# A change to a kernel

A Trainium2 kernel in raw Bass. Each change is traced through the code before it is run; then its result is given, and at the end why.

## The inputs

From the reference program:

~~~python
kernel_name = 'mk_gnn_ffn_d2_gnn_r16_70a71f'
~~~

The reference program's inputs, by name, type and shape:

~~~text
x: float32 [6250, 256]
src: int32 [100000]
dst: int32 [100000]
edge_attr_64: float32 [100000, 64]
L0_gnn_u: float32 [64, 128]
L0_gnn_W1: float32 [448, 512]
L0_gnn_b1: float32 [512]
L0_gnn_W2: float32 [512, 256]
L0_gnn_b2: float32 [256]
L0_ffn_Wr: float32 [256, 8]
L0_ffn_br: float32 [8]
L0_ffn_W1: float32 [8, 256, 512]
L0_ffn_b1: float32 [8, 512]
L0_ffn_W2: float32 [8, 512, 256]
L0_ffn_b2: float32 [8, 256]
L0_ffn_gamma: float32 [256]
L0_ffn_beta: float32 [256]
L1_gnn_W: float32 [256, 256]
L1_ffn_gate_w: float32 [256, 8]
L1_ffn_gate_b: float32 [8]
L1_ffn_w1: float32 [8, 256, 1024]
L1_ffn_b1: float32 [8, 1024]
L1_ffn_w2: float32 [8, 1024, 256]
L1_ffn_b2: float32 [8, 256]
~~~

## The kernel

This version passes the check below. Parts that the changes do not touch are left out, as marked.

~~~python
import concourse.bass as bass
from concourse import mybir
from contextlib import ExitStack
NODES, EDGES, D, DE, DG = 6250, 100000, 256, 64, 128
P = 125
T, ET = NODES // P, EDGES // P
GT = 2
G, N = T // GT, GT * P
EB = 10
B = ET // EB
K = 5
HID0, HID1, HID2 = 512, 512, 1024
E, CAP = 8, 977
# ... lines 14 to 42 left out
assert GA * NK >= KD
FARM = 131072.0
WN = 96
# ... lines 46 to 51 stand in the diff
NV = 4
NS = 4
FAR = 65536.0
# ... lines 55 to 68 left out
class Steps:
    def __init__(self, sem=None):
        self.sem, self.base, self.k = sem, 0, 0
    def up(self):
        self.k += 1
        return 1
    def value(self):
        return self.base + self.k
def in_turns(eng, steps, body, total, head, tail, unit, first=0):
    per = 0
    for g in range(first, first + head):
        had = steps.value()
        body(g)
        per = steps.value() - had
    start = steps.value()
    with eng.Fori((first + head) // unit, (total - tail) // unit) as i:
        for s in range(unit):
            g = i * unit + s
            steps.base, steps.k = start + (g - first - head) * per, 0
            body(g, s)
            assert steps.k == per
    steps.base, steps.k = start + (total - tail - first - head) * per, 0
    for g in range(total - tail, total):
        body(g)
# ... lines 93 to 99 left out
def build(nc, a, out):
# ... lines 101 to 103 left out
    with ctx:
        def sb(name, shape, dt=f32):
            return ctx.enter_context(nc.sbuf_tensor(name, shape, dt))
        def sem(name):
            return ctx.enter_context(nc.semaphore(name))
# ... lines 109 to 125 left out
        big = area("big", [128, T * D])
# ... lines 127 to 131 left out
        xh = sb("xh", [P, 2, GT, D])
        xTg = area("xTg", [128, 2, 2, N])
        yb = sb("yb", [P, 2, GT, D])
        wk_area = sb("wk", [P, 2 * GT * D])
        wk = wk_area[:, :].rearrange("p (s t d) -> p s t d", s=2, t=GT)
        ends = area("ends", [128, 2 * 8 * N])
        KEPT = 3 * ET
# ... lines 139 to 143 left out
        ident = sb("ident", [128, 128])
        before = sb("before", [P, P])
        ones_all = sb("ones", [128, P])
# ... lines 147 to 161 left out
        stat = sb("stat", [P, 2, GT, 6])
# ... lines 163 to 169 left out
        stat5 = sb("stat5", [P, 5, 6])
        mv5 = sb("mv5", [P, 5, 2])
        mv1 = sb("mv1", [P, T, 2])
# ... lines 173 to 176 left out
        dis = sb("dis", [P, T])
# ... lines 178 to 193 left out
        gw = sb("gw", [128, 2, E])
# ... lines 195 to 197 left out
        ps = ctx.enter_context(nc.psum_tensor("ps", [128, 8, 512], f32))
# ... lines 199 to 202 left out
        S, o = cut(big, P, o, 2 * EB * P)
# ... lines 204 to 206 left out
        S = S.rearrange("p (s t q) -> p s t q", s=2, t=EB)
# ... lines 208 to 280 left out
        acc = big[0:P, 0:T * D].rearrange("p (t d) -> p t d", t=T)
        accT = big[:, 0:2 * NB].rearrange("p (c n) -> p c n", c=2)
# ... lines 283 to 294 left out
        hT_flat = hT[:, :, :, :].rearrange("p s m n -> p (s m n)")
        h_in_r = over("h_in_r", "hT", 0, [128, 3, 2, D])
        dst_sel, o = cut(hT_flat, BR, 3 * 2 * D, 2 * 720)
        dst_sel = dst_sel.bitcast(bf16).rearrange("p (s q) -> p s q", s=2)
        kept_dst, o = cut(hT_flat, BR, o, KS)
        at_words, o = cut(hT_flat, 1, o, NHB)
        at_words = at_words.bitcast(i32)
        range_words, o = cut(hT_flat, 1, o, len(RANGES) + 1)
        range_words = range_words.bitcast(i32)
        assert o <= 4000
        kept_lo = xTg[:, :, :, :].rearrange("p a c n -> p (a c n)")[:, 0:KS]
        idx4 = idx_a[:, :, :].rearrange("p s (j k) -> p (s j) k", j=2)
        tab_in = ends[:, 2800:2800 + 2 * ND * TB + ND]
# ... lines 308 to 310 left out
        lo_hot, o = cut(big, P, 0, 2 * EB * P)
        hi_hot, o = cut(big, P, o, 2 * EB * E * ST)
        lo_hot = lo_hot.rearrange("p (s t q) -> p s t q", s=2, t=EB)
        hi_hot = hi_hot.rearrange("p (s t q) -> p s t q", s=2, t=EB)
        slot_token, slot_none, slot_from, slot_to = (wk_area[0:P, k * E * ST:(k + 1) * E * ST] for k in range(4))
        slot_from, slot_to = slot_from.bitcast(u32), slot_to.bitcast(u32)
        gate = big[0:P, 8240:8240 + 10 * T * E].rearrange("p (k q) -> p k q", k=10)
# ... lines 318 to 323 stand in the diff
        XE = -(-2 * ST * XW // 8) * 8
        assert XE + 2 * HID2 + 8 * D <= 8240
        xe = big[0:P, 0:2 * ST * XW].rearrange("p (s t d) -> p s t d", s=2, t=ST)
# ... lines 327 to 331 left out
        w1_hi = [over("w1_hi0", "x", 7000, [128, 2, HID2]), over("w1_hi1", "big", XE, [128, 2, HID2])]
        w2_hi = [over("w2_hi0", "x", 7000 + 2 * HID2, [128, 8, D]), over("w2_hi1", "big", XE + 2 * HID2, [128, 8, D])]
        w1_lo = over("w1_lo", "mid", 0, [128, 2, 2, HID2])
        w2_lo = over("w2_lo", "mid", 4096, [128, 2, 8, D])
        xT_hi = over("xT_hi", "xTg", 0, [128, 2, 2, N])
# ... lines 337 to 348 left out
        s_dve, s_pool = sem("dve_steps"), sem("pool_steps")
# ... lines 350 to 378 left out
        s_onto, s_offs, s_gk, s_pair, s_acc = sem("window_select_set"), sem("window_offsets_set"), [sem(f"half_block_gathered{i}") for i in range(4)], sem("window_sums_in_psum"), sem("window_sums_added")
        s_idx = sem("step_indices_set")
# ... lines 381 to 387 stand in the diff
        s_xe, s_wE = [sem(f"slot_rows_in{i}") for i in range(2)], [sem(f"wE_in{i}") for i in range(2)]
        s_t5, s_t5hi, s_t5lo = sem("slots_T_in_psum"), sem("slots_T_hi"), sem("slots_T_lo")
# ... lines 390 to 398 left out
        s_accT, ACCT = s_cmm, G
        s_upd, UPD = s_h0, 4 * G
        s_hplo, HPLO = s_h1, 2 * G
        s_endk, ENDK = s_raw, 32
        s_tabs, TABS = s_t1, G
# ... lines 404 to 418 left out
        def _(sp):
            steps = Steps()
# ... lines 421 to 466 left out
            sp.dma_start(ends_kept, ends[0:P, 0:KEPT]).then_inc(s_kept, 16)
# ... lines 468 to 484 left out
            def store_h(g, s=None):
                if isinstance(g, int) and g == G - 2:
                    sp.wait_ge(s_oB, G)
                    sp.dma_start(ends[0:P, 0:KEPT], ends_kept).then_inc(s_back, 16)
# ... lines 489 to 532 left out
            def store_x3(g, s=None):
                s = g % 2 if s is None else s
                n = bass.ds(g * GT, GT)
                sp.wait_ge(s_upd, UPD + g + 1)
# ... lines 537 to 546 left out
            sp.wait_ge(s_upd, UPD + 1)
# ... lines 548 to 566 left out
        def _(act):
# ... lines 568 to 572 left out
            def low_column(b):
# ... lines 574 to 581 left out
                act.activation(to_row[k], pos[:, n], ACT.Copy).then_inc(s_col, 1)
# ... lines 583 to 597 left out
            act.dma_start(gw[:, :, :], a["L1_ffn_gate_w"].rearrange("(c p) e -> p c e", p=128)).then_inc(s_cst, 16)
# ... lines 599 to 611 left out
            def T0_copy(g, s):
                act.wait_ge(s_t0, g + 1)
                act.activation(xTg[:, s], ps[:, s, 0:2 * N].rearrange("p (c n) -> p c n", c=2), ACT.Copy).then_inc(s_t0e, 1)
# ... lines 615 to 640 left out
            def place_kept(c, part):
# ... lines 642 to 645 left out
                with act.Fori(*KEEP_PARTS[part]) as h:
                    first = act.value_load(first_words[0:1, bass.ds(c * TB + h, 1)], min_val=0, max_val=KD - CAPS[c])
                    first = nc.s_assert_within(first, 0, KD - CAPS[c], skip_runtime_bounds_check_because="a bucket starts at a tile of its chunk")
                    act.activation(to[:, :, bass.ds(h, 1), o_:o_ + CAPS[c]].rearrange("p c a k -> p c (a k)"), keep[:, :, bass.ds(first, CAPS[c])], ACT.Copy).then_inc(s_kset, 1)
# ... lines 650 to 661 left out
            def aT_copy(g, s):
                act.wait_ge(s_aT, g + 1)
                act.activation(aT[:, s], ps[0:DE, 6, s * N:(s + 1) * N], ACT.Copy).then_inc(s_aTe, 1)
# ... lines 665 to 697 left out
            def x_hi(g, s):
                if not (isinstance(g, int) and g < 2):
                    act.wait_ge(s_hB, g * 4 - 4)
                act.activation(xB_hi[:, s], xnT[:, :, bass.ds(g * N, N)], ACT.Copy).then_inc(s_xhi, 1)
            def T2_copy(g, s):
                act.wait_ge(s_t2, g + 1)
                act.activation(xTg[:, s], ps[:, 0, 0:2 * N].rearrange("p (c n) -> p c n", c=2), ACT.Copy).then_inc(s_t2e, 1)
# ... lines 705 to 713 left out
            def hidden0(g, s):
                def hi(i):
                    act.wait_ge(s_hBe, g * 4 + (i + 1))
                    act.activation(h_hi[:, s, 2 * i:2 * i + 2, :], h0_whole[:, s, 2 * i:2 * i + 2, :], ACT.Copy).then_inc(s_hBhi, 1)
# ... lines 718 to 751 left out
            for k in range(2):
                h = slice(k * HID1, (k + 1) * HID1)
                act.activation(wB1_hi[:, :, h], wB1[:, :, h], ACT.Copy).then_inc(s_wBhi, 1)
            x_hi(0, 0)
            for k in range(2):
                h = slice(4 * k, 4 * k + 4)
                act.activation(wB2_hi[:, h, :], wB2[:, h, :], ACT.Copy, scale=wcol[:, k:k + 1]).then_inc(s_wBhi, 1)
# ... lines 759 to 761 left out
            in_turns(act, steps, ffn0, G, 4, 3, 2)
# ... lines 763 to 765 left out
            def sources(hb, slot, gathers):
                if not (isinstance(hb, int) and hb < 4):
                    act.wait_ge(s_gk[slot], gathers * (16 * HW))
                act.activation(idx4[:, slot, :], src_f[:, bass.ds((HB0 + hb) * HW, HW)], ACT.Copy).then_inc(s_idx, 1)
# ... lines 770 to 777 left out
            def adjacency_copy(r, q, i):
                w, s = RANGES[r][0], q % 2
                act.wait_ge(s_adj, ADJ + q + 12 * i + 1)
# ... lines 781 to 790 stand in the diff
                    if not (isinstance(hb, int) and hb >= NHB):
                        select_nodes(hb, (m + 2) % 4)
            def in_order_copies():
# ... lines 794 to 800 left out
            def msg_copy(b, s=None):
                s = b % 2 if s is None else s
                act.wait_ge(s_mmm, b + 1)
                if not (isinstance(b, int) and b < 2):
# ... lines 805 to 814 stand in the diff
                for k in range(K):
                    for c in range(8):
# ... lines 817 to 827 stand in the diff
                act.activation(weight_piece(k, w1_hi[es], w2_hi[es]), weight_piece(k, w1E[:, es], w2E[:, es]), ACT.Copy).then_inc(s_whi, 1)
            def T5_hi(q, s):
                act.wait_ge(s_t5, q + 1)
                act.activation(xT_hi[:, s], ps[:, s, 0:2 * N].rearrange("p (c n) -> p c n", c=2), ACT.Copy).then_inc(s_t5hi, 1)
            def hidden5(q, s, es):
                fixed = isinstance(q, int)
                def hi(i):
                    act.wait_ge(s_h5e, q * 4 + (i + 1))
                    act.activation(h_hi[:, s, 2 * i:2 * i + 2, :], h_whole[:, 2 * i:2 * i + 2, :], ACT.Copy).then_inc(s_hhi, 1)
# ... lines 837 to 848 left out
            def expert(e, es=None):
                last = isinstance(e, int) and e == E - 1
                es = e % 2 if es is None else es
# ... lines 852 to 872 left out
        def _(pool):
            steps = Steps()
            nc.gpsimd.memset(ident[:, :], 0.0).then_inc(s_pool, steps.up())
            nc.gpsimd.memset(not_first[:, :], 0.0).then_inc(s_pool, steps.up())
            nc.gpsimd.memset(before[:, :], 0.0).then_inc(s_pool, steps.up())
            nc.gpsimd.memset(ones_all[:, :], 1.0).then_inc(s_pool, steps.up())
# ... lines 879 to 922 left out
            nc.gpsimd.tensor_tensor(dis[:, :], deg[:, :], neg_half[:, :], ALU.pow).then_inc(s_pool, steps.up())
            pool.wait_ge(s_pool, steps.value())
            nc.gpsimd.tensor_tensor(dis[:, :], dis[:, :], has[:, :], ALU.mult).then_inc(s_dis, 1)
# ... lines 926 to 929 left out
            def hidden0_lo(g, s, quarters):
                for i in quarters:
                    m = slice(2 * i, 2 * i + 2)
                    pool.wait_ge(s_hBhi, g * 4 + (i + 1))
                    nc.gpsimd.tensor_tensor(h0_lo[:, s, m, :], h0_whole[:, s, m, :], h_hi[:, s, m, :].bitcast(f32), ALU.subtract).then_inc(s_hBlo, 1)
            def h_lo_part(g):
                pool.wait_ge(s_hrow, g + 1)
                nc.gpsimd.tensor_tensor(h_part_r[:, :, 1], h_row, h_part_r[:, :, 0].bitcast(f32), ALU.subtract).then_inc(s_hplo, 1)
# ... lines 938 to 991 left out
            def hidden_lo(q, s):
                if not (isinstance(q, int) and q < 2):
                    pool.wait_ge(s_o5, q - 1)
                for i in range(4):
                    m = slice(2 * i, 2 * i + 2)
                    pool.wait_ge(s_hhi, q * 4 + (i + 1))
                    nc.gpsimd.tensor_tensor(h_lo[:, s, m, :], h_whole[:, m, :], h_hi[:, s, m, :].bitcast(f32), ALU.subtract).then_inc(s_hlo, 1)
# ... lines 999 to 1037 left out
        def _(dve):
            v = nc.vector
            st = Steps(s_dve)
            unsorted = Steps(s_dvf)
            def settle(c=st):
                dve.wait_ge(c.sem, c.value())
            def settle_fixed():
                settle()
                dve.nop(nofuse=True)
# ... lines 1047 to 1062 left out
            def positions(c):
# ... lines 1064 to 1067 left out
                total, full, rest, tiles, rows, starts = (bk_one[:, i:i + 1] for i in range(6))
# ... lines 1069 to 1091 left out
                v.tensor_tensor(bk_cnt, bk_ends[:, 1:TB + 1], bk_ends[:, 0:TB], ALU.subtract).then_inc(s_hist, 1)
# ... lines 1093 to 1101 left out
                v.scalar_tensor_tensor(tiles, rest, 0.0, full, ALU.is_gt, ALU.add).then_inc(s_dve, st.up())
                settle()
                v.tensor_scalar(rows, tiles, float(BR), None, ALU.mult).then_inc(s_hist, 1)
                dve.wait_ge(s_histp, 3 * c + 2)
                base = ps[0:P, 5, 64:64 + TB]
                v.scalar_tensor_tensor(base, ps[0:P, 5, 0:TB], -1.0 - FAR, bk_ends[:, 0:TB], ALU.add, ALU.subtract).then_inc(s_dve, st.up())
# ... lines 1108 to 1110 left out
                v.tensor_tensor(count, count, base.unsqueeze(2).to_broadcast([P, TB, n]), ALU.add).then_inc(s_dve, st.up())
# ... lines 1112 to 1143 left out
            v.tensor_scalar(step_off[:, 0:1], step_off[:, 0:1], 512.0 - PB * CW, float(CW), ALU.mult, ALU.add).then_inc(s_dve, st.up())
            settle()
            v.tensor_scalar(step_off[0:1, 0:1], step_off[0:1, 0:1], 0.0, None, ALU.mult).then_inc(s_dve, st.up())
# ... lines 1147 to 1163 stand in the diff
            for c in range(4, len(CB)):
                positions(c)
            dve.wait_ge(s_raw, 32)
# ... lines 1167 to 1172 left out
            for c in range(ND):
                b_ = EB * CFIRST[FIRST_OF[c]]
                v.tensor_scalar(windows[:, 2 * CFIRST[c]:2 * (CLAST[c] + 1)], dst_f[0:1, b_:b_ + 1].to_broadcast([1, 2 * CB[c]]),
# ... lines 1176 to 1185 left out
            v.tensor_tensor(not_dst.rearrange("p (b k) -> p b k", k=HW), ps[0:P, 3, 0:2 * B].unsqueeze(2).to_broadcast([P, 2 * B, HW]),
                            dst_f.rearrange("p (b k) -> p b k", k=HW), ALU.subtract).then_inc(s_dve, st.up())
# ... lines 1188 to 1195 left out
            def count_hot(q, s):
# ... lines 1197 to 1199 left out
                v.tensor_tensor(ohh[:, s], hi_near.unsqueeze(1).to_broadcast([P, CT, T]),
                                hi[:, n].unsqueeze(2).to_broadcast([P, CT, T]), ALU.is_equal).then_inc(s_dve, st.up())
                v.tensor_tensor(ohl[:, s], lo_near[0:P, 0:P].unsqueeze(1).to_broadcast([P, CT, P]),
                                lo[:, n].unsqueeze(2).to_broadcast([P, CT, P]), ALU.is_equal).then_inc(s_csel, 1)
# ... lines 1204 to 1216 left out
            v.tensor_scalar(in_order[:, :], ps[0:1, 4, 16:17], bk_ge[0:1, 250:251], float(EDGES), ALU.subtract, ALU.is_equal).then_inc(s_sched, 1)
# ... lines 1218 to 1222 left out
            def sorted_hot(g, s=None, kept=True):
# ... lines 1224 to 1229 left out
                v.tensor_tensor(node_hot[:, s % 2], lo_near.unsqueeze(1).to_broadcast([BR, GA, BR]),
                                rows2[:, s, :, CW:CW + 1].to_broadcast([BR, GA, BR]), ALU.is_equal).then_inc(s_hot2, 1)
# ... lines 1232 to 1245 left out
            def rows_to_add(s, col, rows, done, c=st):
                v.tensor_tensor(SL, S[:, s], not_first[:, :].unsqueeze(1).to_broadcast([P, EB, P]), ALU.mult).then_inc(c.sem, c.up())
# ... lines 1248 to 1265 left out
            def ln_stats(rows, s, stat_, mv_, var_, ready, meanwhile=None):
                dve.nop(nofuse=True)
                for t in range(GT):
                    v.bn_stats(stat_[:, s, t, :], rows(t)).then_inc(s_dve, st.up())
# ... lines 1270 to 1272 left out
                for t in range(GT):
                    v.bn_aggr(mv_[:, s, t, :], stat_[:, s, t, :]).then_inc(s_dve, st.up())
# ... lines 1275 to 1291 left out
            def mlp(g, s=None):
# ... lines 1293 to 1298 left out
                xs = x[:, bass.ds(g * GT, GT), :]
                dve.wait_ge(s_o0, g + 1)
                v.tensor_tensor(yb[:, s], ps[0:P, 4 + s, :].rearrange("p (t d) -> p t d", t=GT),
                                b2A[:, :].unsqueeze(1).to_broadcast([P, GT, D]), ALU.add).then_inc(s_o0e, 1)
                dve.wait_ge(s_o0e, g + 1)
                v.tensor_tensor(xs, xs, yb[:, s], ALU.add).then_inc(s_dve, st.up())
# ... lines 1305 to 1307 left out
                v.tensor_copy(mv1[:, bass.ds(g * GT, GT), :], mv2[:, s]).then_inc(s_dve, st.up())
# ... lines 1309 to 1313 left out
            v.scalar_tensor_tensor(ln1_bias[:, :], mv1[:, :, 0:1].rearrange("p t a -> p (t a)"), -1.0, rstd1[:, :], ALU.mult, ALU.mult).then_inc(s_lnb, 1)
# ... lines 1315 to 1321 left out
            def less_max(dst, src_, n):
                v.tensor_reduce(rt[:, 9, 6:7], src_, AX, ALU.max).then_inc(s_dve, st.up())
                settle()
                v.tensor_scalar(dst, src_, rt[:, 9, 6:7], None, ALU.subtract).then_inc(s_e1, 1)
# ... lines 1326 to 1346 left out
            v.tensor_scalar(rt[:, 10, 0:2], rt[:, 13, 0:2], rt[:, 13, 0:1], None, ALU.subtract).then_inc(s_e1, 1)
# ... lines 1348 to 1356 left out
            def x_lo(g, s):
                dve.wait_ge(s_xhi, g + 1)
                v.tensor_tensor(xB_lo[:, s], xnT[:, :, bass.ds(g * N, N)], xB_hi[:, s].bitcast(f32), ALU.subtract).then_inc(s_xlo, 1)
            for k in range(2):
                h = slice(k * HID1, (k + 1) * HID1)
                dve.wait_ge(s_wBhi, k + 1)
                v.tensor_tensor(wB1_lo[:, :, h], wB1[:, :, h], wB1_hi[:, :, h].bitcast(f32), ALU.subtract).then_inc(s_wBlo, 1)
            x_lo(0, 0)
            for k in range(2):
                h = slice(4 * k, 4 * k + 4)
                dve.wait_ge(s_wBhi, k + 3)
                v.scalar_tensor_tensor(wB2_lo[:, h, :], wB2[:, h, :], wcol[:, k:k + 1], wB2_hi[:, h, :].bitcast(f32), ALU.mult, ALU.subtract).then_inc(s_wBlo, 1)
            x_lo(1, 1)
            x_lo(2, 0)
            def ffn0(g, s=None):
                fixed = isinstance(g, int)
                s = g % 2 if s is None else s
                xs = x[:, bass.ds(g * GT, GT), :]
# ... lines 1375 to 1386 left out
                v.tensor_tensor(xs, xs, wide(beta), ALU.add).then_inc(s_dve, st.up())
# ... lines 1388 to 1402 left out
                for t in range(GT):
                    i_ = v.tensor_scalar(xh[:, s, t, :], x[:, bass.ds(g * GT + t, 1), :].rearrange("p a d -> p (a d)"),
                                         mv2[:, s, t, 0:1], rstd2[:, s, t:t + 1], ALU.subtract, ALU.mult)
                i_.then_inc(s_x2, 1)
            in_turns(dve, st, ffn0, G, 2, 3, 2)
            def add_window(hb, s):
                word = dve.value_load(at_words[0:1, bass.ds(hb, 1)], min_val=0, max_val=NODES)
                word = nc.s_assert_within(word, 0, NODES, skip_runtime_bounds_check_because="a window starts at a node")
                rows = accT[:, :, bass.ds(word, WN)]
# ... lines 1412 to 1415 left out
            def add_range(r):
                w = RANGES[r][0]
                word = dve.value_load(range_words[0:1, r:r + 1], min_val=0, max_val=NB - w)
                word = nc.s_assert_within(word, 0, NB - w, skip_runtime_bounds_check_because="a range is set to end at NB at most")
                dve.wait_ge(s_prod, PROD + (r + 1) * TB)
                dve.wait_ge(s_acc, 16 * (r + 1) - (r < len(RANGES) - 1))
                for c in range(2):
                    rows = accT[:, c, bass.ds(word, w)]
# ... lines 1424 to 1426 left out
            def select_edges(r, h, q, i):
# ... lines 1428 to 1431 left out
                v.tensor_tensor(node_sel[:, s, 0:n, :], near[:, 0:BR].unsqueeze(1).to_broadcast([BR, n, BR]),
                                kept_lo[:, bass.ds(h * n + KEPT_AT[r], n)].unsqueeze(2).to_broadcast([BR, n, BR]), ALU.is_equal)
                v.tensor_tensor(dst_sel[:, s, 0:n * w].rearrange("p (k w) -> p k w", w=w), near[:, 0:w].unsqueeze(1).to_broadcast([BR, n, w]),
                                dst_rel[:, bass.ds(h * n + REL_AT[r], n)].unsqueeze(2).to_broadcast([BR, n, w]), ALU.is_equal).then_inc(s_dsel2, 1)
# ... lines 1436 to 1442 left out
            sorted_ = Steps(s_tabs)
            sorted_.base = TABS
# ... lines 1445 to 1450 stand in the diff
                    v.tensor_scalar(range_words[0:1, r:r + 1], base[0:1, :], float(off), None, ALU.add).then_inc(s_tabs, sorted_.up())
                    v.tensor_scalar(less_base[:, r:r + 1], base, -1.0, -(FARM + off + 1.0), ALU.mult, ALU.add).then_inc(s_tabs, sorted_.up())
                for k, (r, c) in enumerate(MADD):
                    v.tensor_tensor(to_rel[k], tab_in[:, c * TB:(c + 1) * TB].unsqueeze(2).to_broadcast([BR, TB, CAPS[c]]),
                                    iota_f[:, 0:CAPS[c]].unsqueeze(1).to_broadcast([BR, TB, CAPS[c]]), ALU.is_gt).then_inc(s_tabs, sorted_.up())
                settle(sorted_)
                for k, (r, c) in enumerate(MADD):
                    v.tensor_scalar(to_rel[k], to_rel[k], FARM, less_base[:, r:r + 1], ALU.mult, ALU.add).then_inc(s_tabs, sorted_.up())
                settle(sorted_)
                for k, (r, c) in enumerate(MADD):
                    o_ = sum(CAPS[j] for j in RANGES[r][1] if j < c)
                    n = STEP_TILES[r]
                    v.tensor_tensor(dst_rel[:, REL_AT[r]:REL_AT[r] + TB * n].rearrange("p (h k) -> p h k", h=TB)[:, :, o_:o_ + CAPS[c]],
                                    kept_dst[:, KEPT_AT[r]:KEPT_AT[r] + TB * n].rearrange("p (h k) -> p h k", h=TB)[:, :, o_:o_ + CAPS[c]],
                                    to_rel[k], ALU.add).then_inc(s_tabs, sorted_.up())
                settle(sorted_)
                for r in range(len(RANGES)):
                    select_edges(r, 0, r * TB, 0)
                    if r:
                        add_range(r - 1)
# ... lines 1471 to 1484 stand in the diff
                    xs = x[:, n, :].rearrange("p a d -> p (a d)")
                    i_ = v.scalar_tensor_tensor(xs, acc[:, n, :].rearrange("p a d -> p (a d)"), dis[:, n], xs, ALU.mult, ALU.add)
                i_.then_inc(s_upd, 1)
            def msg_select(b, s, turn):
                c = unsorted
# ... lines 1490 to 1496 left out
                v.tensor_tensor(S[:, s], rowb[:, s], col.unsqueeze(2).to_broadcast([P, EB, P]), ALU.is_equal).then_inc(c.sem, c.up())
                settle(c)
                rows_to_add(s, col, idx_b[:, s, :], s_dsel, c)
            def sum_tables(g, s, turn):
                c = unsorted
                dve.wait_ge(s_drow[s], turn * (16 * K) + 16 * (B // 2))
                for k in range(1, K):
                    o_ = acc[:, bass.ds(g * GT, GT), :] if k == K - 1 else yb[:, s]
                    v.tensor_tensor(o_, tab[:, s, 0] if k == 1 else yb[:, s], tab[:, s, k], ALU.add).then_inc(
# ... lines 1506 to 1510 left out
            v.memset(big[:, 0:2 * NB], 0.0).then_inc(s_dve, st.up())
            settle()
# ... lines 1513 to 1519 stand in the diff
                by_turns(msg_select, (0, B), unsorted)
                by_turns(sum_tables, (0, G - 1), unsorted)
# ... lines 1522 to 1529 stand in the diff
                v.tensor_tensor(o_, i0, i1, op).then_inc(s_dve, st.up())
                settle()
# ... lines 1532 to 1536 left out
                settle()
            def per_token(k):
                return g50[:, k, :].unsqueeze(2).to_broadcast([P, T, E])
# ... lines 1540 to 1549 stand in the diff
            red(g50[:, 0, :], gate3[:, 0], ALU.max)
            v.tensor_tensor(gate3[:, 1], gate3[:, 0], per_token(0), ALU.subtract).then_inc(s_gate, 1)
            dve.wait_ge(s_e1x, 4)
            red(g50[:, 1, :], gate3[:, 1], ALU.add)
            red(g50[:, 2, :], gate3[:, 1], ALU.max)
# ... lines 1555 to 1557 left out
            tt(gate3[:, 2], gate3[:, 1], per_token(2), ALU.is_ge)
            ts(gate3[:, 3], gate3[:, 2], -float(E), float(E), ALU.mult, ALU.add)
            tt(gate3[:, 4], gate3[:, 3], per_expert(e_iota[:, :]), ALU.add)
            red(g50[:, 4, :], gate3[:, 4], ALU.min)
            v.tensor_tensor(gate3[:, 5], per_expert(e_iota[:, :]), per_token(4), ALU.is_equal).then_inc(s_gate, 1)
            dve.wait_ge(s_grk, 1)
            v.tensor_copy(gate[:, 6, :], ps[0:P, 2, 0:T * E]).then_inc(s_dve, st.up())
            v.tensor_copy(gate[:, 7, :], ps[0:P, 3, 0:T * E]).then_inc(s_dve, st.up())
            v.memset(gate[:, 8, :], 1.0).then_inc(s_dve, st.up())
            settle()
            for e in range(E):
                v.tensor_tensor_scan(gate3[:, 9, :, e], gate3[:, 8, :, e], gate3[:, 7, :, e], 0.0, ALU.mult, ALU.add).then_inc(s_dve, st.up())
            settle()
            tt(gate3[:, 9], gate3[:, 9], gate3[:, 7], ALU.subtract)
            tt(gate3[:, 9], gate3[:, 9], gate3[:, 6], ALU.add)
            tt(gate3[:, 9], gate3[:, 9], gate3[:, 5], ALU.mult)
            red(g50[:, 5, :], gate3[:, 9], ALU.add)
            ts(g50[:, 6, :], g50[:, 5, :], float(CAP), None, ALU.is_lt)
            ts(tile_end, e_iota[:, :], float(P), None, ALU.mult)
            tt(gate3[:, 9], g50[:, 5, :].unsqueeze(2).to_broadcast([P, T, ST]), tile_end.unsqueeze(1).to_broadcast([P, T, ST]), ALU.is_ge)
            red(g50[:, 7, :], gate3[:, 9], ALU.add)
# ... lines 1579 to 1582 left out
            tt(g50[:, 11, :], g50[:, 9, :], g50[:, 6, :], ALU.mult)
            v.tensor_scalar(g50[:, 12, :], n_iota[:, :], 1.0, None, ALU.add).then_inc(s_gate, 1)
            dve.wait_ge(s_gate, 4)
            for c in range(T // EB):
# ... lines 1587 to 1590 left out
                v.tensor_tensor(hi_, lo_iota[:, 1:1 + E * ST].unsqueeze(1).to_broadcast([P, EB, E * ST]),
                                g50[:, 11, n].unsqueeze(2).to_broadcast([P, EB, E * ST]), ALU.is_equal).then_inc(s_dve, st.up())
                v.tensor_tensor(lo_, lo_iota[:, 0:P].unsqueeze(1).to_broadcast([P, EB, P]),
                                g50[:, 10, n].unsqueeze(2).to_broadcast([P, EB, P]), ALU.is_equal).then_inc(s_dve, st.up())
                settle()
                v.tensor_tensor(hi_, hi_, g50[:, 12, n].unsqueeze(2).to_broadcast([P, EB, E * ST]), ALU.mult).then_inc(s_hot, 1)
# ... lines 1597 to 1603 left out
            def split_weights(e, es, k):
                piece = weight_piece(k, w1E[:, es], w2E[:, es])
                dve.wait_ge(s_whi, e * 4 + (k + 1))
                v.tensor_tensor(weight_piece(k, w1_lo[:, es], w2_lo[:, es]), piece, weight_piece(k, w1_hi[es], w2_hi[es]).bitcast(f32),
                                ALU.subtract).then_inc(s_wlo, 1)
            def T5_lo(q, s):
                dve.wait_ge(s_t5hi, q + 1)
                v.tensor_tensor(xT_lo[:, s], ps[:, s, 0:2 * N].rearrange("p (c n) -> p c n", c=2), xT_hi[:, s].bitcast(f32), ALU.subtract).then_inc(s_t5lo, 1)
# ... lines 1612 to 1618 left out
            def expert_out(e, es=None):
                fixed = isinstance(e, int)
                es = e % 2 if es is None else es
                for j in range(QE):
# ... lines 1623 to 1641 left out
                    v.tensor_tensor(r[:, 0], ps[0:P, 4 + s, :].rearrange("p (t d) -> p t d", t=GT),
                                    b2E[:, es, :].unsqueeze(1).to_broadcast([P, GT, D]), ALU.add).then_inc(s_dve, st.up())
# ... lines 1644 to 1673 left out
        def _(pe):
            steps = Steps()
            mm, tr = nc.tensor.matmul, nc.tensor.transpose
# ... lines 1677 to 1697 left out
            mm(ps[:, 3, 0:2 * B], ones[0:1, 0:1].to_broadcast([1, 128]), windows[:, :], start=True, stop=True).then_inc(s_schp, 1)
# ... lines 1699 to 1873 left out
            in_turns(pe, steps, ffn0, G, 4, 3, 2)
# ... lines 1875 to 1896 left out
            def products(r, q, i, first=False, last=False):
                w, s, slot = RANGES[r][0], q % 2, q % 3
                pe.wait_ge(s_adje, ADJE + q + 12 * i + 1)
                pe.wait_ge(s_hin[slot], HIN[slot] + 16 * (q // 3 + 1) + 64 * i)
                for c in range(2):
# ... lines 1902 to 1907 stand in the diff
                        q = r * TB + k + 1
# ... lines 1909 to 1914 stand in the diff
                    if r:
                        pe.wait_ge(s_radd, RADD + r)
                    turns(pe, r, sum_turn)
                    products(r, r * TB + TB - 1, 0, last=True)
# ... lines 1919 to 1927 stand in the diff
                for j in range(2):
                    pe.wait_ge(s_gk[2 * s + j], turns * (16 * HW))
                if not first:
                    pe.wait_ge(s_mcp, b)
# ... lines 1932 to 1942 stand in the diff
                msg_sums(0, 0, 1, first=True)
                msg_sums(1, 1, 1)
                with pe.Fori(1, B // 2) as i:
# ... lines 1946 to 1973 stand in the diff
            for c in range(T // EB):
                pe.wait_ge(s_hot, c + 1)
# ... lines 1976 to 1979 left out
            def T5(q, s):
# ... lines 1981 to 1983 left out
                for t in range(GT):
                    for c in range(2):
                        i_ = tr(ps[:, s, c * N + t * P:c * N + (t + 1) * P], xh[:, s, t, c * 128:(c + 1) * 128], ident[0:P, 0:P])
# ... lines 1987 to 2048 left out
~~~

## The check

Each version is built for the chip and then run in the instruction-level simulator with its race detector on. The run must end, and the outputs must be finite and agree with the reference within bounds. A version can fail by a data race, a semaphore race, a deadlock, NaN or inf, wrong values, a read of memory that it has not written, or a refusal by the build. The simulator fills memory that was never written with NaN and refuses most reads of bytes that still belong to an earlier tile.

## Change 1, to the kernel above

~~~diff
--- before.py
+++ after.py
@@ -46,6 +46,7 @@
 HB0 = 2 * DB
 NHB = 2 * B - HB0
 NB = NODES + 128
+IW = 128 + E
 FIRST_OF_RANGE = tuple(min(r for r in range(len(RANGES)) if c in RANGES[r][1]) for c in range(ND))
 MADD = tuple((r, c) for r in range(len(RANGES)) for c in RANGES[r][1])
 WP = GA // 2
@@ -318,6 +319,10 @@
         gate3 = gate.rearrange("p k (t e) -> p k t e", t=T)
         g50 = xg[:, :, :, :].rearrange("p s t d -> p (s t d)")[:, 0:16 * T].rearrange("p (k t) -> p k t", k=16)
         prob = row3[:, :, PROB - D]
+        acc_gate = gate[:, 4:6, :].rearrange("p k q -> p (k q)").rearrange("p (t c e) -> p t c e", t=T, c=2)
+        x_now = big[0:P, 6600:6600 + D]
+        xT1 = big[:, 12240:12240 + 2 * P].rearrange("p (c n) -> p c n", c=2)
+        id_gw = big[:, 12504:12504 + 2 * IW].rearrange("p (c n) -> p c n", c=2)
         tile_end, gate_sum = g50[:, 14, 0:E], g50[:, 15, 0:E]
         from_idx = idx_a[:, :, 0:ST]
         out_idx = idx_b[:, :, 0:ST]
@@ -381,7 +386,7 @@
         s_dvf, s_branch, s_fzd, s_fs = sem("dve_steps_unsorted"), sem("branch_zeros_set"), sem("node_tables_zeroed"), sem("node_tables_summed")
         s_drow = [sem(f"dst_rows_then_tables_in{i}") for i in range(2)]
         s_mt = [sem(f"msg_scattered{k}") for k in range(K)]
-        s_v3, s_r3, s_t3, s_t3e, s_l3 = sem("ln3_var"), sem("ln3_rstd"), sem("x3_T_in_psum"), sem("x3_T_in_sbuf"), sem("gate_in_psum")
+        s_v3, s_r3, s_t3, s_t3e, s_l3 = sem("ln3_var"), sem("ln3_rstd"), sem("x_T_in_psum"), sem("x_T_in_sbuf"), sem("gate_parts_set")
         s_gate, s_grk = sem("gate_args_probs_onehot_slots"), sem("gate_ranks_then_tokens_in_psum")
         s_rows, s_prob = [sem(f"x3_rows_written{i}") for i in range(2)], sem("probabilities_written")
         s_hot, s_from = sem("slot_onehots_set"), sem("slot_indices_set")
@@ -781,10 +786,27 @@
                 if not (isinstance(i, int) and q + 12 * i < 2):
                     act.wait_ge(s_prod, PROD + q + 12 * i - 1)
                 act.activation(adj[:, s, 0:w], ps[:, 2 + s, 0:w], ACT.Copy).then_inc(s_adje, 1)
+            def gate_tile(w):
+                act.wait_ge(s_t3, w + 1)
+                if not (isinstance(w, int) and w == 0):
+                    act.activation(gate[:, 2, bass.ds(w * E - E, E)], ps[0:P, 7, 2 * P:2 * P + E], ACT.Copy)
+                if not (isinstance(w, int) and w == T - 1):
+                    act.activation(x_now, x[:, bass.ds(w + 1, 1), :].rearrange("p a d -> p (a d)"), ACT.Copy)
+                i_ = act.activation(xT1, ps[:, 7, 0:2 * P].rearrange("p (c n) -> p c n", c=2), ACT.Copy)
+                i_.then_inc(s_t3e, 1)
+            def last_gate_tile():
+                act.wait_ge(s_t3, T + 1)
+                act.activation(gate[:, 2, (T - 1) * E:T * E], ps[0:P, 7, 2 * P:2 * P + E], ACT.Copy)
             def copy_turn(r, i):
                 for m in range(4):
                     for k in range(3 * m, 3 * m + 3):
                         adjacency_copy(r, r * TB + k + 1, i)
+                    w = r * 16 + i * 4 + m - 1
+                    if r < 3 or (r == 3 and isinstance(i, int) and w < T):
+                        if not (isinstance(w, int) and w < 0):
+                            gate_tile(w)
+                    elif r == 3 and isinstance(w, int) and w == T:
+                        last_gate_tile()
                     hb = r * 16 + i * 4 + m + 2
                     if not (isinstance(hb, int) and hb + 1 >= NHB):
                         sources(hb + 1, (m + 3) % 4, r * 4 + i + (m + 3) // 4)
@@ -805,10 +827,20 @@
                     for k in range(K):
                         act.wait_ge(s_mt[k], 16 * EB // K * (b - 1))
                 act.activation(ms[:, s].rearrange("p (h t) d -> p h (t d)", h=5), ps[0:P, 0:5, :], ACT.Copy).then_inc(s_mcp, 1)
+            def acc_gate_copy(g, s=None):
+                s = g % 2 if s is None else s
+                act.wait_ge(s_accT, ACCT + g + 1)
+                act.activation(acc_gate[:, bass.ds(g * GT, GT)], ps[0:P, 2 * s:2 * s + 2, 0:2 * IW].rearrange("p t (c n) -> p t c n", c=2)[:, :, :, 128:IW], ACT.Copy).then_inc(s_l3, 1)
+            def gate_copy(g, s=None):
+                s = g % 2 if s is None else s
+                act.wait_ge(s_t3, g + 1)
+                act.activation(xTg[:, s], ps[:, 2 + s, 0:2 * N].rearrange("p (c n) -> p c n", c=2), ACT.Copy).then_inc(s_t3e, 1)
             act.wait_ge(s_sched, 1)
             act.wait_ge(s_back, 64)
             with act.If_eq(act.to_reg(act.value_load(in_order[0:1, 0:1], min_val=0, max_val=1)), 1):
+                act.activation(x_now, x[:, 0, :], ACT.Copy).then_inc(s_t3e, 1)
                 in_order_copies()
+                in_turns(act, Steps(), acc_gate_copy, G, 2, 1, 2)
             with act.Else():
                 act.wait_ge(s_branch, 1)
                 z2 = hT[0:P, 0, :, :].rearrange("p m n -> p (m n)")
@@ -817,11 +849,7 @@
                         act.dma_start(node_sum[k].rearrange("(p t) d -> p (t d)", p=P)[:, c * 1632:(c + 1) * 1632], z2[:, 0:1632]).then_inc(s_fzd, 16)
                 in_turns(act, steps, msg_copy, B, 2, 2, 2)
                 act.wait_ge(s_fzd, 16 * 8 * K)
-            def gate_copy(g, s=None):
-                s = g % 2 if s is None else s
-                act.wait_ge(s_t3, g + 1)
-                act.activation(xTg[:, s], ps[:, 2 + s, 0:2 * N].rearrange("p (c n) -> p c n", c=2), ACT.Copy).then_inc(s_t3e, 1)
-            in_turns(act, steps, gate_copy, G, 4, 3, 2)
+                in_turns(act, Steps(), gate_copy, G, 4, 3, 2)
             act.wait_ge(s_gate, 1)
             act.activation(gate[:, 1, :], gate[:, 1, :], ACT.Exp).then_inc(s_e1x, 1)
             def split_weights(e, es, k):
@@ -1147,17 +1175,18 @@
             settle()
             for c in range(4):
                 positions(c)
-            def x_stats(b, s=None):
+            def x_stats(b, s=None, c=st):
                 tiles = b * 5
                 dve.nop(nofuse=True)
                 for t in range(5):
-                    v.bn_stats(stat5[:, t, :], x[:, bass.ds(tiles + t, 1), :].rearrange("p a d -> p (a d)")).then_inc(s_dve, st.up())
-                settle_fixed()
+                    v.bn_stats(stat5[:, t, :], x[:, bass.ds(tiles + t, 1), :].rearrange("p a d -> p (a d)")).then_inc(c.sem or s_dve, c.up())
+                settle(c)
+                dve.nop(nofuse=True)
                 for t in range(5):
-                    v.bn_aggr(mv5[:, t, :], stat5[:, t, :]).then_inc(s_dve, st.up())
-                settle()
-                v.tensor_copy(mv1[:, bass.ds(tiles, 5), :], mv5[:, :, :]).then_inc(s_dve, st.up())
-                settle()
+                    v.bn_aggr(mv5[:, t, :], stat5[:, t, :]).then_inc(c.sem or s_dve, c.up())
+                settle(c)
+                v.tensor_copy(mv1[:, bass.ds(tiles, 5), :], mv5[:, :, :]).then_inc(c.sem or s_dve, c.up())
+                settle(c)
             dve.wait_ge(s_x, 16 * (T // EB))
             in_turns(dve, st, x_stats, T // 5, 2, 0, 2)
             v.tensor_scalar(rstd1[:, :], mv1[:, :, 1:2].rearrange("p t a -> p (t a)"), EPS, None, ALU.add).then_inc(s_v0, 1)
@@ -1445,6 +1474,9 @@
             def in_order_sums():
                 v.tensor_copy(near[:, 0:2 * P], iota_f[:, :]).then_inc(s_tabs, sorted_.up())
                 v.tensor_scalar(near[:, 2 * P:4 * P], iota_f[:, :], 2.0 * P, None, ALU.add).then_inc(s_tabs, sorted_.up())
+                for c in range(2):
+                    v.tensor_copy(id_gw[:, c, 0:128], ident[:, :]).then_inc(s_tabs, sorted_.up())
+                    v.tensor_copy(id_gw[:, c, 128:IW], gw[:, c, :]).then_inc(s_tabs, sorted_.up())
                 v.tensor_copy(at_words, windows[0:1, HB0:2 * B]).then_inc(s_tabs, sorted_.up())
                 for r, (w, chunks, off) in enumerate(RANGES):
                     base = tab_in[:, 2 * ND * TB + chunks[0]:2 * ND * TB + chunks[0] + 1]
@@ -1471,14 +1503,27 @@
                     turns(dve, r, select_turn)
                 add_window(NHB - 1, (NHB - 1) % 2)
                 add_range(len(RANGES) - 1)
+            def ln3_stats(g, s):
+                dve.wait_ge(s_upd, UPD + g + 1)
+                dve.nop(nofuse=True)
+                for t in range(GT):
+                    v.bn_stats(stat[:, s, t, :], x[:, bass.ds(g * GT + t, 1), :].rearrange("p a d -> p (a d)")).then_inc(s_tabs, sorted_.up())
+                settle(sorted_)
+                dve.nop(nofuse=True)
+                for t in range(GT):
+                    v.bn_aggr(mv1[:, bass.ds(g * GT + t, 1), :].rearrange("p a k -> p (a k)"), stat[:, s, t, :]).then_inc(s_tabs, sorted_.up())
+            def x3_stats(b, s=None):
+                x_stats(b, s, unsorted)
             def add_sums(g, s=None):
                 s = g % 2 if s is None else s
                 dve.wait_ge(s_accT, ACCT + g + 1)
                 for t in range(GT):
                     n = bass.ds(g * GT + t, 1)
-                    xs = x[:, n, :].rearrange("p a d -> p (a d)")
-                    i_ = v.scalar_tensor_tensor(xs, ps[0:P, s, t * D:(t + 1) * D], dis[:, n], xs, ALU.mult, ALU.add)
+                    xs = x[:, n, :].rearrange("p a (c d) -> p (a c) d", c=2)
+                    i_ = v.scalar_tensor_tensor(xs, ps[0:P, 2 * s + t, 0:2 * IW].rearrange("p (c n) -> p c n", c=2)[:, :, 0:128], dis[:, n], xs, ALU.mult, ALU.add)
                 i_.then_inc(s_upd, 1)
+                if not (isinstance(g, int) and g == 0):
+                    ln3_stats(g - 1, 1 - s)
             def add_rows(g, s=None):
                 for t in range(GT):
                     n = bass.ds(g * GT + t, 1)
@@ -1513,7 +1558,9 @@
             dve.wait_ge(s_back, 64)
             with dve.If_eq(dve.to_reg(dve.value_load(in_order[0:1, 0:1], min_val=0, max_val=1)), 1):
                 in_order_sums()
-                in_turns(dve, Steps(), add_sums, G, 2, 1, 2)
+                in_turns(dve, sorted_, add_sums, G, 2, 1, 2)
+                ln3_stats(G - 1, (G - 1) % 2)
+                settle(sorted_)
             with dve.Else():
                 dve.wait_ge(s_hrow, G)
                 v.memset(hT[:, 0, :, :], 0.0).then_inc(s_branch, 1)
@@ -1522,8 +1569,12 @@
                 sum_tables(G - 1, 0, G // 2 + 1)
                 dve.wait_ge(s_fs, G)
                 in_turns(dve, Steps(), add_rows, G, 2, 1, 2)
-            dve.wait_ge(s_upd, UPD + G)
-            in_turns(dve, st, x_stats, T // 5, 2, 0, 2)
+                dve.wait_ge(s_upd, UPD + G)
+                in_turns(dve, unsorted, x3_stats, T // 5, 2, 0, 2)
+                v.memset(acc_gate, 0.0).then_inc(unsorted.sem, unsorted.up())
+                dve.wait_ge(s_l3, G)
+                v.tensor_copy(gate[:, 2, :], ps[0:P, 6, 0:T * E]).then_inc(unsorted.sem, unsorted.up())
+                settle(unsorted)
             v.tensor_scalar(rstd1[:, :], mv1[:, :, 1:2].rearrange("p t a -> p (t a)"), EPS, None, ALU.add).then_inc(s_v3, 1)
             v.tensor_copy(row3[:, :, 0:1], mv1[:, :, 0:1]).then_inc(s_dve, st.up())
             def tt(o_, i0, i1, op):
@@ -1540,10 +1591,12 @@
             def per_expert(r):
                 return r.unsqueeze(1).to_broadcast([P, T, E])
             dve.wait_ge(s_l3, G)
-            v.tensor_copy(gate_sum, ps[0:P, 7, 0:E]).then_inc(s_dve, st.up())
-            settle()
+            v.tensor_copy(gate_sum, ps[0:P, 5, 0:E]).then_inc(s_dve, st.up())
+            tt(gate3[:, 6], acc_gate[:, :, 0, :], acc_gate[:, :, 1, :], ALU.add)
+            tt(gate3[:, 6], gate3[:, 6], dis[:, :].unsqueeze(2).to_broadcast([P, T, E]), ALU.mult)
+            tt(gate3[:, 2], gate3[:, 2], gate3[:, 6], ALU.add)
             tt(gate3[:, 1], row3[:, :, 0:1].to_broadcast([P, T, E]), per_expert(gate_sum), ALU.mult)
-            tt(gate3[:, 0], ps[0:P, 6, 0:T * E].rearrange("p (t e) -> p t e", t=T), gate3[:, 1], ALU.subtract)
+            tt(gate3[:, 0], gate3[:, 2], gate3[:, 1], ALU.subtract)
             dve.wait_ge(s_r3, 1)
             tt(gate3[:, 0], gate3[:, 0], row3[:, :, 1:2].to_broadcast([P, T, E]), ALU.mult)
             tt(gate3[:, 0], gate3[:, 0], per_expert(gb[:, :]), ALU.add)
@@ -1902,6 +1955,19 @@
                     for k in range(2):
                         i_ = mm(ps[:, c, 0:w], h_in_r[:, slot, k, c * 128:(c + 1) * 128], adj[:, s, 0:w], start=(first and k == 0), stop=(last and k == 1))
                 i_.then_inc(s_prod, 1)
+            def gate_tile(w):
+                fixed = isinstance(w, int)
+                pe.wait_ge(s_t3e, w + 1)
+                if not (fixed and w == 0):
+                    for c in range(2):
+                        i_ = mm(ps[0:P, 7, 2 * P:2 * P + E], xT1[:, c, :], gw[:, c, :], start=(c == 0), stop=(c == 1))
+                if not (fixed and w == T):
+                    for c in range(2):
+                        i_ = tr(ps[:, 7, c * P:(c + 1) * P], x_now[:, c * 128:(c + 1) * 128], ident[0:P, 0:P])
+                i_.then_inc(s_t3, 1)
+            def gate_sums():
+                for c in range(2):
+                    mm(ps[0:P, 5, 0:E], ones_all[:, :], gw[:, c, :], start=(c == 0), stop=(c == 1))
             def sum_turn(r, i):
                 for m in range(4):
                     for k in range(3 * m, 3 * m + 3):
@@ -1909,6 +1975,9 @@
                         adjacency(r, q, i)
                         products(r, q - 1, i, first=(isinstance(i, int) and i == 0 and k == 0))
                     window_sums(r * 16 + i * 4 + m, m, r * 4 + i + 1)
+                    w = r * 16 + i * 4 + m
+                    if r < 3 or (r == 3 and isinstance(i, int) and w <= T):
+                        gate_tile(w)
             def in_order_sums():
                 for r in range(len(RANGES)):
                     adjacency(r, r * TB, 0)
@@ -1919,9 +1988,10 @@
             def sums_T(g, s):
                 if g >= 2:
                     pe.wait_ge(s_upd, UPD + g - 1)
+                    pe.wait_ge(s_l3, g - 1)
                 for t in range(GT):
                     for c in range(2):
-                        i_ = tr(ps[0:P, s, t * D + c * 128:t * D + (c + 1) * 128], accT[:, c, g * N + t * P:g * N + (t + 1) * P], ident[:, :])
+                        i_ = mm(ps[0:P, 2 * s + t, c * IW:(c + 1) * IW], accT[:, c, g * N + t * P:g * N + (t + 1) * P], id_gw[:, c, :], start=True, stop=True)
                 i_.then_inc(s_accT, 1)
             def msg_sums(b, s, turns, first=False):
                 pe.wait_ge(s_dsel, b + 1)
@@ -1932,11 +2002,29 @@
                 for i in range(EB):
                     i_ = mm(ps[0:P, i // 2, (i % 2) * D:(i % 2 + 1) * D], S[:, s, i, :], mg[:, s, i, :], start=True, stop=True)
                 i_.then_inc(s_mmm, 1)
+            def T3(g, s):
+                pe.wait_ge(s_upd, UPD + g + 1)
+                if not (isinstance(g, int) and g < 2):
+                    pe.wait_ge(s_t3e, g - 1)
+                for t in range(GT):
+                    for c in range(2):
+                        i_ = tr(ps[:, 2 + s, c * N + t * P:c * N + (t + 1) * P], x[:, g * GT + t, c * 128:(c + 1) * 128], ident[0:P, 0:P])
+                i_.then_inc(s_t3, 1)
+            def gate_mm(g):
+                s = g % 2
+                if g < G - 1:
+                    T3(g + 1, 1 - s)
+                pe.wait_ge(s_t3e, g + 1)
+                for t in range(GT):
+                    for c in range(2):
+                        i_ = mm(ps[0:P, 6, (g * GT + t) * E:(g * GT + t + 1) * E], xTg[:, s, c, t * P:(t + 1) * P], gw[:, c, :], start=(c == 0), stop=(c == 1))
+                i_.then_inc(s_l3, 1)
             pe.wait_ge(s_hrow, G)
             with pe.If_eq(pe.to_reg(pe.value_load(in_order[0:1, 0:1], min_val=0, max_val=1)), 1):
                 in_order_sums()
                 pe.wait_ge(s_acc, NHB)
                 pe.wait_ge(s_radd, RADD + len(RANGES))
+                gate_sums()
                 for g in range(G):
                     sums_T(g, g % 2)
             with pe.Else():
@@ -1946,28 +2034,10 @@
                     msg_sums(i * 2, 0, i + 1)
                     msg_sums(i * 2 + 1, 1, i + 1)
                 pe.wait_ge(s_mcp, B)
-            def T3(g, s):
-                pe.wait_ge(s_upd, UPD + g + 1)
-                if not (isinstance(g, int) and g < 2):
-                    pe.wait_ge(s_t3e, g - 1)
-                for t in range(GT):
-                    for c in range(2):
-                        i_ = tr(ps[:, 2 + s, c * N + t * P:c * N + (t + 1) * P], x[:, g * GT + t, c * 128:(c + 1) * 128], ident[0:P, 0:P])
-                i_.then_inc(s_t3, 1)
-            def gate_mm(g):
-                s = g % 2
-                if g < G - 1:
-                    T3(g + 1, 1 - s)
-                pe.wait_ge(s_t3e, g + 1)
-                for t in range(GT):
-                    for c in range(2):
-                        i_ = mm(ps[0:P, 6, (g * GT + t) * E:(g * GT + t + 1) * E], xTg[:, s, c, t * P:(t + 1) * P], gw[:, c, :], start=(c == 0), stop=(c == 1))
-                i_.then_inc(s_l3, 1)
-            for c in range(2):
-                mm(ps[0:P, 7, 0:E], ones_all[:, :], gw[:, c, :], start=(c == 0), stop=(c == 1))
-            T3(0, 0)
-            for g in range(G):
-                gate_mm(g)
+                gate_sums()
+                T3(0, 0)
+                for g in range(G):
+                    gate_mm(g)
             pe.wait_ge(s_gate, 3)
             mm(ps[0:P, 2, 0:T * E], before[:, :], gate[:, 5, :], start=True, stop=True)
             mm(ps[0:P, 3, 0:T * E], ones[:, :], gate[:, 5, :], start=True, stop=True).then_inc(s_grk, 1)
~~~

### Trace

1. Inventory of the hunks, in order.
 - Constants: `IW = 128 + E` = 136.
 - Views: `acc_gate` is `gate[:, 4:6]`. `x_now` is big 6600:6856, `xT1` is big 12240:12490 and `id_gw` is big 12504:12776.
 - Semaphore display names only for `s_t3`, `s_t3e`, `s_l3`.
 - ACT: `gate_tile` and `last_gate_tile` write `gate[:, 2]`, `x_now` and `xT1` from `x` and PSUM bank 7. `acc_gate_copy` reads banks 2s and 2s+1. `gate_copy` moves into the Else.
 - DVE: `x_stats` takes a counter. `id_gw` is filled. `ln3_stats` follows `add_sums`, which now reads banks 2s+t. The Else gets its own statistics, a zeroed `acc_gate` and a copy of bank 6. The gate sum comes from bank 5.
 - PE: `gate_tile` uses bank 7, `gate_sums` uses bank 5, and `sums_T` becomes a matmul with `id_gw`. T3 and `gate_mm` move into the Else.

2. Counts on the tile handshake. ACT sends `s_t3e` = 1 with `x_now` for tile 0. PE `gate_tile(0)` waits for 1, transposes into bank 7 and raises `s_t3` to 1. ACT `gate_tile(0)` waits for 1, loads tile 1, copies `xT1` and raises `s_t3e` to 2. PE `gate_tile(1)` waits for 2, multiplies and transposes. At w = 25 the waits are 26 on both sides. At w = 50 = T, PE waits for 51; ACT reached 51 with `gate_tile(49)`. PE raises `s_t3` to 51 and `last_gate_tile` waits for T + 1 = 51. The handshake balances.

3. Order of the copy turns. ACT runs window w-1 at the place where PE runs w: `w = r * 16 + i * 4 + m - 1`. For r = 3, i = 0, m = 2, PE does w = 50; ACT at m = 3 has w = 50 and takes the last tile. The next PE adjacency wants ACT's `s_adje`, and ACT's tile copy wants only a PE `gate_tile` already issued. No cycle appears in the printed lines.

4. Bank 7 inside the handshake. PE writes bank 7 after `s_t3e`, and ACT reads it after `s_t3`. ACT's logit copy precedes the `xT1` copy that carries the increment, and ScalarE is a strict FIFO. This handoff is closed. Which bank `window_sums` uses is left out.

5. Do the new `big` views meet live data? `big` has T*D = 12800 columns, and `accT = big[:, 0:2 * NB]` with NB = 6250 + 128 = 6378 covers 0:12756. Its second half starts at 6378, so node n with c = 1 is column 6378 + n.
 - `x_now` 6600:6856 is nodes 222 to 477.
 - `gate[:, 2]` starts at 8240 + 800 = 9040 and ends at 9440, so nodes 2662 to 3061.
 - `xT1` 12240:12490 is nodes 5862 to 6111.
 - `id_gw` from 12504 on is nodes 6126 to 6249 and the pad.

 All of these lie inside `accT`, on node columns that `sums_T` later reads.

6. Are those columns free at the time? `v.memset(big[:, 0:2 * NB], 0.0)` zeroes them before the branch. `add_window` and `add_range` form `rows = accT[:, :, bass.ds(word, WN)]` and the range form over nodes. The exact adding lines are left out, but the names and the zeroing make it an accumulation. The tile work runs while windows 0 to 50 are being added. A range near node 222 therefore lands on `x_now`. Later windows add to `xT1`, `gate[:, 2]` and `id_gw` residue, and `id_gw` and the logits are then read after having been added to. The last group, g = 24, c = 1, reads big 12378:12628, which crosses both `xT1` and `id_gw`. Nothing clears them again in the printed lines.

7. Is even the first write ordered? ACT waits `s_sched` 1 and `s_back` 64, then issues `act.activation(x_now, x[:, 0, :], ACT.Copy)`. The memset is a DVE instruction that sends to `s_dve`, and DVE itself waits `s_back` after it. The `s_back` DMA printed at `store_h` hangs on `s_oB`, a different chain. No printed wait makes ACT follow the memset, so the two writes to big 6600:6856 appear unordered. The code of the other `s_back` DMAs is left out. Even with that pair ordered, `x_now` rewrites on ACT and range additions on DVE have no direct wait between them: their order goes through PE.

8. The sums stage. PE `sums_T(g)` fills banks 2s and 2s+1 and raises `s_accT`. For g = 0 these are banks 0 and 1; for g = 1, banks 2 and 3; for g = 24, banks 0 and 1. PE waits on both `s_upd` and `s_l3` (g - 1) before it reuses a pair, so the writer is guarded from both readers. Each output ends at column 272 of 512, within one bank.

9. Are the two readers kept apart? DVE `add_sums` waits `s_accT, ACCT + g + 1` and reads `ps[0:P, 2 * s + t, ...]`. ACT `acc_gate_copy` waits for the same value and reads `ps[0:P, 2 * s:2 * s + 2, ...]`. Neither waits for the other. Both read banks 0 and 1, partitions 0 to 124, at g = 0. The Trainium skill's PSUM page says that ScalarE and VectorE on one bank and quadrant at once raise `PSUM_COLLISION`, reads against reads included, disjoint columns too. By contrast `T5_lo` waits `s_t5hi`, behind ACT's read. This pair has no such order, and both are released by one increment.

10. Remaining places. `acc_gate_copy` writes `gate[:, 4:6]`, big 9840:10640, which is `accT` c = 1 nodes 3462 to 4261, while PE is still reading `accT` for later groups. At g = 0 ACT writes columns for tiles 0 and 1, that is nodes 3462 to 3493, which PE reads at g = 13 and 14 with c = 1. The values there would be replaced by gate parts. ACT's write is ordered before PE's later read by `s_l3`, so this one yields wrong sums.

11. `ln3_stats` waits for `s_upd` of its group and settles on `sorted_`. With ten increments per middle trip counted alike, `in_turns` stays consistent: head g = 0 has none and g = 1 has four, `per` is taken from the last head trip, and the loop trips have four. (The "ten" is corrected: two `bn_stats` and two `bn_aggr` make four.)

12. The Else branch. `gate_sums`, T3 and `gate_mm` stand as before, `acc_gate` is zeroed after `acc` has been consumed, and the bank 6 copy waits `s_l3` G. No fault stands out. The changed fast path is the in-order branch, and the inputs that choose it are not shown.

13. Weighing. On the in-order path there are unordered accesses in `big` (ACT's `x_now` against the DVE memset), and ACT and DVE reads of one PSUM bank released together. Wrong `accT` sums follow as well, but they would be compared only at the end. The race detector should report during the run, so the forecast is a data race, with wrong values as the next possibility.

Verdict before the run: it fails with a data race (chance of passing: 5 in 100).

### Result

The version failed with a data race.

~~~text
RaceCondition: Single-core race (core 0)
WRITE(big) without proper synchronization with prior op WRITE(big) which is DVE instruction #1504, but this WRITE is only synchronized with DVE instructions through #1503.
Prior Instruction I-12824 : DVE Memset wait:S[xn_lo]>=25 out=[dt.float32@big_set:[[12800, 128], [1, 12756]]] mode=Const constant=0  update:S[dve_steps]++1
Current Instruction I-4324 : ACT Activation out=[dt.float32@big_set+6600:[[12800, 125], [1, 256]]] in=[dt.float32@x_set:[[12800, 125], [1, 256]], 0, 1, 0] func=ActivationFunctionType.Copy  update:S[x_T_in_sbuf]++1
~~~

## Trying a fix

Step 7 found it: DVE #1504 (I-12824) zeroes big 0:12756, while ACT I-4324 writes x_now at big+6600 ordered only through #1503. Step 5's overlap means a wait alone cannot cure it: the scratch must leave accT. Step 9's shared bank reads are separated too.

~~~diff
--- before.py
+++ after.py
@@ -320,8 +320,8 @@
         g50 = xg[:, :, :, :].rearrange("p s t d -> p (s t d)")[:, 0:16 * T].rearrange("p (k t) -> p k t", k=16)
         prob = row3[:, :, PROB - D]
-        acc_gate = gate[:, 4:6, :].rearrange("p k q -> p (k q)").rearrange("p (t c e) -> p t c e", t=T, c=2)
-        x_now = big[0:P, 6600:6600 + D]
-        xT1 = big[:, 12240:12240 + 2 * P].rearrange("p (c n) -> p c n", c=2)
-        id_gw = big[:, 12504:12504 + 2 * IW].rearrange("p (c n) -> p c n", c=2)
+        acc_gate = xTg[0:P, :, :, :].rearrange("p a c n -> p (a c n)")[:, 0:2 * T * E].rearrange("p (t c e) -> p t c e", t=T, c=2)
+        x_now = xh[:, :, :, :].rearrange("p s t d -> p (s t d)")[:, 0:D]
+        x_gate = xh[:, :, :, :].rearrange("p s t d -> p (s t d)")[:, D:D + T * E]
+        xT1 = sb("x_tile_T", [128, 2, P])
         tile_end, gate_sum = g50[:, 14, 0:E], g50[:, 15, 0:E]
         from_idx = idx_a[:, :, 0:ST]
@@ -790,12 +790,12 @@
                 act.wait_ge(s_t3, w + 1)
                 if not (isinstance(w, int) and w == 0):
-                    act.activation(gate[:, 2, bass.ds(w * E - E, E)], ps[0:P, 7, 2 * P:2 * P + E], ACT.Copy)
+                    act.activation(x_gate[:, bass.ds(w * E - E, E)], ps[0:P, 7, 2 * P:2 * P + E], ACT.Copy)
                 if not (isinstance(w, int) and w == T - 1):
                     act.activation(x_now, x[:, bass.ds(w + 1, 1), :].rearrange("p a d -> p (a d)"), ACT.Copy)
-                i_ = act.activation(xT1, ps[:, 7, 0:2 * P].rearrange("p (c n) -> p c n", c=2), ACT.Copy)
+                i_ = act.activation(xT1[:, :, :], ps[:, 7, 0:2 * P].rearrange("p (c n) -> p c n", c=2), ACT.Copy)
                 i_.then_inc(s_t3e, 1)
             def last_gate_tile():
                 act.wait_ge(s_t3, T + 1)
-                act.activation(gate[:, 2, (T - 1) * E:T * E], ps[0:P, 7, 2 * P:2 * P + E], ACT.Copy)
+                act.activation(x_gate[:, (T - 1) * E:T * E], ps[0:P, 7, 2 * P:2 * P + E], ACT.Copy)
             def copy_turn(r, i):
                 for m in range(4):
@@ -830,5 +830,5 @@
             def acc_gate_copy(g, s=None):
                 s = g % 2 if s is None else s
-                act.wait_ge(s_accT, ACCT + g + 1)
+                act.wait_ge(s_upd, UPD + g + 1)
                 act.activation(acc_gate[:, bass.ds(g * GT, GT)], ps[0:P, 2 * s:2 * s + 2, 0:2 * IW].rearrange("p t (c n) -> p t c n", c=2)[:, :, :, 128:IW], ACT.Copy).then_inc(s_l3, 1)
             def gate_copy(g, s=None):
@@ -1475,7 +1475,4 @@
                 v.tensor_copy(near[:, 0:2 * P], iota_f[:, :]).then_inc(s_tabs, sorted_.up())
                 v.tensor_scalar(near[:, 2 * P:4 * P], iota_f[:, :], 2.0 * P, None, ALU.add).then_inc(s_tabs, sorted_.up())
-                for c in range(2):
-                    v.tensor_copy(id_gw[:, c, 0:128], ident[:, :]).then_inc(s_tabs, sorted_.up())
-                    v.tensor_copy(id_gw[:, c, 128:IW], gw[:, c, :]).then_inc(s_tabs, sorted_.up())
                 v.tensor_copy(at_words, windows[0:1, HB0:2 * B]).then_inc(s_tabs, sorted_.up())
                 for r, (w, chunks, off) in enumerate(RANGES):
@@ -1572,7 +1569,7 @@
                 dve.wait_ge(s_upd, UPD + G)
                 in_turns(dve, unsorted, x3_stats, T // 5, 2, 0, 2)
+                dve.wait_ge(s_l3, G)
                 v.memset(acc_gate, 0.0).then_inc(unsorted.sem, unsorted.up())
-                dve.wait_ge(s_l3, G)
-                v.tensor_copy(gate[:, 2, :], ps[0:P, 6, 0:T * E]).then_inc(unsorted.sem, unsorted.up())
+                v.tensor_copy(x_gate, ps[0:P, 6, 0:T * E]).then_inc(unsorted.sem, unsorted.up())
                 settle(unsorted)
             v.tensor_scalar(rstd1[:, :], mv1[:, :, 1:2].rearrange("p t a -> p (t a)"), EPS, None, ALU.add).then_inc(s_v3, 1)
@@ -1595,5 +1592,5 @@
             tt(gate3[:, 6], acc_gate[:, :, 0, :], acc_gate[:, :, 1, :], ALU.add)
             tt(gate3[:, 6], gate3[:, 6], dis[:, :].unsqueeze(2).to_broadcast([P, T, E]), ALU.mult)
-            tt(gate3[:, 2], gate3[:, 2], gate3[:, 6], ALU.add)
+            tt(gate3[:, 2], x_gate.rearrange("p (t e) -> p t e", t=T), gate3[:, 6], ALU.add)
             tt(gate3[:, 1], row3[:, :, 0:1].to_broadcast([P, T, E]), per_expert(gate_sum), ALU.mult)
             tt(gate3[:, 0], gate3[:, 2], gate3[:, 1], ALU.subtract)
@@ -1992,5 +1989,6 @@
                 for t in range(GT):
                     for c in range(2):
-                        i_ = mm(ps[0:P, 2 * s + t, c * IW:(c + 1) * IW], accT[:, c, g * N + t * P:g * N + (t + 1) * P], id_gw[:, c, :], start=True, stop=True)
+                        tr(ps[0:P, 2 * s + t, c * IW:c * IW + 128], accT[:, c, g * N + t * P:g * N + (t + 1) * P], ident[:, :])
+                        i_ = mm(ps[0:P, 2 * s + t, c * IW + 128:(c + 1) * IW], accT[:, c, g * N + t * P:g * N + (t + 1) * P], gw[:, c, :], start=True, stop=True)
                 i_.then_inc(s_accT, 1)
             def msg_sums(b, s, turns, first=False):
~~~

No new write touches accT before its last read: x_now and the logits use 656 of xh's 1024 columns, acc_gate uses 800 of xTg's 1000 after kept_lo is consumed, and id_gw disappears. ACT follows DVE's bank reads through s_upd. The main risk is room for xT1, 1000 bytes per partition, since the SBUF total is left out; a left-out use of xh is the next. These weigh about evenly against passing. Chance of passing: 52 in 100.

The patched version was refused by the build.

~~~text
AssertionError: ran out of SBUF while allocating tensor x_tile_T (dt.float32[128, 2, 125]); need 1000B, have 480B (base=228864, top=229344)
  line 2115, in kernel: build(nc, aps, out)
  line 325, in build: xT1 = sb("x_tile_T", [128, 2, P])
  line 107, in sb: return ctx.enter_context(nc.sbuf_tensor(name, shape, dt))
~~~

### A second try, on top of the first

The run does not refute the first cause; its patch fell short. The build stopped at the new allocation, before the simulator could judge the other edits. The message gives the arithmetic: x_tile_T, [128, 2, 125] in float32, takes 2 * 125 * 4 = 1000 bytes per partition, and 229344 - 228864 leaves 480. The first patch's line xT1 = sb("x_tile_T", [128, 2, P]) set this off. A repair must find 250 columns on all 128 partitions without new space. xh has them: its 2 * 2 * 256 = 1024 columns hold x_now and the logits in 256 + 400 = 656, leaving 368. It is declared on 125 partitions, but the allocator reserves those bytes on all 128. Declaring 128 and keeping xh as its first P partitions therefore costs nothing, and xT1 fits at 656:906.

~~~diff
--- before.py
+++ after.py
@@ -131,5 +131,6 @@
         xg = xg_area[:, :].rearrange("p (s t d) -> p s t d", s=2, t=GT)
         inv = sb("inv", [BR, TB])
-        xh = sb("xh", [P, 2, GT, D])
+        xh_all = sb("xh", [128, 2, GT, D])
+        xh = xh_all[0:P, :, :, :]
         xTg = area("xTg", [128, 2, 2, N])
         yb = sb("yb", [P, 2, GT, D])
@@ -323,5 +324,5 @@
         x_now = xh[:, :, :, :].rearrange("p s t d -> p (s t d)")[:, 0:D]
         x_gate = xh[:, :, :, :].rearrange("p s t d -> p (s t d)")[:, D:D + T * E]
-        xT1 = sb("x_tile_T", [128, 2, P])
+        xT1 = xh_all[:, :, :, :].rearrange("p s t d -> p (s t d)")[:, D + T * E:D + T * E + 2 * P].rearrange("p (c n) -> p c n", c=2)
         tile_end, gate_sum = g50[:, 14, 0:E], g50[:, 15, 0:E]
         from_idx = idx_a[:, :, 0:ST]
~~~

The allocation now matches the passing kernel's per-partition bytes, so the space refusal goes. x_now, logits and xT1 occupy 0:256, 256:656 and 656:906 of xh, disjoint and outside accT. What remains is a left-out line that still uses xh during the in-order windows, or needs xh as a tensor rather than a view, and a further fault that the first race hid. The printed handshakes balance, so passing is somewhat likelier than not. Chance of passing: 60 in 100.

The patched version passed the check.

The run passes, so the scratch in `xh` and `xTg` is accepted. It proves no hunk alone, and the patched version was not run on a chip. That `xh` is idle during the windows was a guess at left-out lines. "must find 250 columns ... without new space" is too strong: 480 bytes, 120 columns, were still free. The patch cures the fault. It gives up the single matmul with `id_gw` and the overlapped bank reads of ACT and DVE.

## Why change 1 failed

The rule comes from the skill's architecture page: engines run in parallel and are ordered only through semaphores, so two overlapping accesses on two engines, at least one of them a write, need one. Before the change, no printed ACT line of the in-order branch wrote a view that is printed as part of `big`; where `adj` and `idx_a` lie is left out.

The first try met a second rule: a tensor allocated with `nc.sbuf_tensor` must fit what is left in each partition, and one declared on fewer partitions still takes its bytes on all of them.

A chip would be harmed. A late memset can zero `x_now`. Even with that pair ordered, node sums and tile data overwrite each other (not run).

The trace in hindsight. The forecast was right. Step 7 decided it: "No printed wait makes ACT follow the memset". The message settles the doubt about the left-out `s_back` code. The faulting copy stands in the in-order branch, so that branch was very likely taken.

False steps:
- Step 5, "All of these lie inside `accT`": `id_gw` ends at 12776, `accT` at 12756, so 20 columns lie outside.
- Step 10, "which PE reads at g = 13 and 14": nodes 3462 to 3493 are all in g = 13 (3250 to 3499).
- Step 12, "`gate_sums`, T3 and `gate_mm` stand as before": the gate sum moved from bank 7 to bank 5.

Step 9's bank clash is absent from the patched version: `acc_gate_copy` waits `s_upd, UPD + g + 1`. No run reported that clash. Step 4 left the bank of `window_sums` open.

To carry over. When a change carves new scratch out of a large shared buffer, intersect its columns with every other view of that buffer, whole-buffer memsets included. Then find the semaphores that order the new write against each overlapping write or read on another engine, and check that neither side still needs its data when the other writes there.
